# A change to a kernel

A Trainium2 kernel in Tile. Each change is traced through the code before it is run; then its result is given, and at the end why.

## The inputs

From the reference program:

~~~python
kernel_name = 'mk_sandwich_d1_jaxref_r4_2899e7'
_drawn_inputs = setup_inputs
def setup_inputs(seed: int=0):
    np.random.seed(seed)
    _w = jnp.asarray
    def _L0_attn_setup():
        import jax, jax.numpy as jnp
        import numpy as np
        B, S, DIM, HD = (64, 200, 256, 128)
        BASE = 10000.0
        def _rope(t, cos, sin):
            tr = t[..., 0::2]
            ti = t[..., 1::2]
            rr = tr * cos - ti * sin
            ri = tr * sin + ti * cos
            return jnp.stack([rr, ri], axis=-1).reshape(t.shape)
        key = jax.random.key(seed)
        ks = jax.random.split(key, 5)
        x = jax.random.normal(ks[0], (B, S, DIM), jnp.float32)
        si = DIM ** (-0.5)
        so = HD ** (-0.5)
        wq = jax.random.normal(ks[1], (HD, DIM), jnp.float32) * si
        wk = jax.random.normal(ks[2], (HD, DIM), jnp.float32) * si
        wv = jax.random.normal(ks[3], (HD, DIM), jnp.float32) * si
        wo = jax.random.normal(ks[4], (DIM, HD), jnp.float32) * so
        return {'x': x, 'wq': wq, 'wk': wk, 'wv': wv, 'wo': wo}
    _L0_attn_in = _L0_attn_setup()
    def _L0_ffn_setup():
        import jax, jax.numpy as jnp
        import numpy as np
        EPS = 1e-09
        RMS_EPS = 1e-06
        TOP_K = 2
        LOOPS = 2
        def _rmsnorm(x, w):
            var = jnp.mean(x * x, axis=-1, keepdims=True)
            return x * jax.lax.rsqrt(var + RMS_EPS) * w
        def _swiglu(x, w1, w3, w2):
            h = jax.nn.silu(x @ w1) * (x @ w3)
            return h @ w2
        key = jax.random.key(seed)
        ks = jax.random.split(key, 5)
        B, S, D, F, E = (4, 512, 256, 512, 8)
        z = jax.random.normal(ks[0], (B, S, D), dtype=jnp.float32)
        norm_w = jnp.ones((D,), dtype=jnp.float32)
        router_w = jax.random.normal(ks[1], (D, E), dtype=jnp.float32) * 0.02
        w1 = jax.random.normal(ks[2], (E, D, F), dtype=jnp.float32) * 0.02
        w3 = jax.random.normal(ks[3], (E, D, F), dtype=jnp.float32) * 0.02
        w2 = jax.random.normal(ks[4], (E, F, D), dtype=jnp.float32) * 0.02
        return {'z': z, 'norm_w': norm_w, 'router_w': router_w, 'w1': w1, 'w3': w3, 'w2': w2}
    _L0_ffn_in = _L0_ffn_setup()
    _d = {'L0_attn_x': _L0_attn_in['x'], 'L0_attn_wq': _L0_attn_in['wq'], 'L0_attn_wk': _L0_attn_in['wk'], 'L0_attn_wv': _L0_attn_in['wv'], 'L0_attn_wo': _L0_attn_in['wo'], 'L0_ffn_norm_w': _L0_ffn_in['norm_w'], 'L0_ffn_router_w': _L0_ffn_in['router_w'], 'L0_ffn_w1': _L0_ffn_in['w1'], 'L0_ffn_w3': _L0_ffn_in['w3'], 'L0_ffn_w2': _L0_ffn_in['w2']}
    _x0 = _d['L0_attn_x']
    _d['L0_attn_x'] = jax.random.normal(jax.random.fold_in(jax.random.key(seed), 1), (2, 2048, 256), dtype=_x0.dtype)
    del _x0
    return _d
def setup_inputs(seed=0):
    import zlib
    import numpy as np
    out = dict(_drawn_inputs(seed))
    spreads = {'L0_ffn_norm_w': (1.0, 0.6)}
    factors = {'L0_ffn_router_w': 4.253, 'L0_ffn_w1': 3.705, 'L0_ffn_w3': 3.655, 'L0_ffn_w2': 3.656}
    for name, (base, spread) in spreads.items():
        noise = np.random.default_rng([zlib.crc32(name.encode()), seed]).standard_normal(out[name].shape)
        drawn = base * np.exp(spread * noise) if base else spread * noise
        out[name] = jnp.asarray(drawn.astype(out[name].dtype))
    for name, factor in factors.items():
        out[name] = (out[name] * factor).astype(out[name].dtype)
    return out
~~~

## The kernel

This version passes the check below. Parts that the changes do not touch are left out, as marked.

~~~python
import itertools
import math
from contextlib import ExitStack
import concourse.bass as bass
import concourse.tile as tile
from concourse import mybir
from concourse._compat import with_exitstack
from concourse.masks import make_identity
F32 = mybir.dt.float32
I32 = mybir.dt.int32
BF16 = mybir.dt.bfloat16
AF = mybir.ActivationFunctionType
ALU = mybir.AluOpType
AX = mybir.AxisListType
PSUM = bass.MemoryType.PSUM
DRAM = bass.MemoryType.DRAM
P = 128
G = 4
# ... lines 19 to 21 left out
LOOPS = 2
TOP_K = 2
# ... lines 24 to 40 left out
):
    nc = tc.nc
    ctx.enter_context(tc.manual_schedule())
    B, S, D = x.shape
    HD = wq.shape[0]
    E, _, F = w1.shape
    ND = D // P
    NF = F // P
    TB = G * P
    NT = S // P
# ... lines 51 to 53 left out
    T = B * NT
    NX = TOP_K * T + E - 1
    SPLIT = NT + 2
    GROUPS = ((0, SPLIT), (SPLIT, T))
    NM = max(t1 - t0 for t0, t1 in GROUPS)
    FULL = TOP_K * SPLIT
    WHOLE = FULL - (E - 1)
    Z = D + E
    WE = 2 * ND * F + NF * Z
    R = D + 1
    xb = x.rearrange("b s d -> (b s) d").rearrange("(n t p) d -> n p t d", t=G, p=P)
# ... lines 65 to 68 left out
    const = ctx.enter_context(tc.tile_pool(name="const", bufs=1, **left))
    wpool = ctx.enter_context(tc.tile_pool(name="experts", bufs=1, **left))
    small = ctx.enter_context(tc.tile_pool(name="small", bufs=4, **left))
    dram = ctx.enter_context(tc.tile_pool(name="scratch", bufs=1, space=DRAM))
    bigs = [ctx.enter_context(ExitStack()) for _ in range(B)]
    x1d = [
        dram.tile([P, 2, D], F32, name=f"x1d{i}", tag=f"x1d{i}") for i in range(T // 2)
    ]
    given = [
        dram.tile([(NX + 2 * T) * P, Z if l < LOOPS - 1 else D], F32, name=f"given{l}", tag=f"given{l}")
        for l in range(LOOPS)
# ... lines 80 to 86 stand in the diff
    nc.gpsimd.memset(neg_half, -0.5)
# ... lines 88 to 96 stand in the diff
    column = const.tile([P, P], F32, name="column")
    low = const.tile([P, 1], F32, name="low")
    high = const.tile([P, TOP_K, T], F32, name="high")
    def constants():
        nc.gpsimd.affine_select(
            out=before,
            in_=ones[:, :P],
            pattern=[[1, P]],
# ... lines 105 to 107 left out
            channel_multiplier=-1,
        )
# ... lines 110 to 119 stand in the diff
            k = [n for _, n in what["pattern"]]
            if len(k) == 3:
# ... lines 122 to 127 left out
        numbers(spare, pattern=[[P, NX]], base=0, channel_multiplier=1)
        numbers(first_row, pattern=[[P, NX]], base=0, channel_multiplier=0)
        numbers(column, pattern=[[1, P]], base=0, channel_multiplier=0)
# ... lines 131 to 137 stand in the diff
    csum = const.tile([P, E], F32, name="csum")
    woT = const.tile([P, D + E], F32, name="woT")
    mvs = const.tile([P, 3, T, 2], F32, name="mvs")
# ... lines 141 to 153 left out
    def ln_stats(src, n, kept=None):
        st = small.tile([P, G, 6], F32, tag="ln_st", name="ln_st")
        if kept is None:
            mv = small.tile([P, G, 2], F32, tag="ln_mv", name="ln_mv")
            rstd = small.tile([P, G], F32, tag="ln_rstd", name="ln_rstd")
        else:
            k, t0 = kept
            mv = mvs[:, k, t0 : t0 + n, :]
            rstd = rds[:, k, t0 : t0 + n]
        for t in range(n):
            nc.vector.bn_stats(st[:, t, :], src[:, t, :])
            nc.vector.bn_aggr(mv[:, t, :], st[:, t, :])
        rsqrt(rstd[:, :n], mv[:, :n, 1], LN_EPS)
        return mv, rstd
# ... lines 168 to 195 left out
    def load_blocks(dst, rows, i, n, engines=(nc.sync,) * 4):
        w = D // 4
        return [
            engines[b].dma_start(
                out=dst[32 * b : 32 * (b + 1), :].rearrange("t (a d) -> t a d", d=w),
                in_=rows[i * P : (i + n) * P, b * w : (b + 1) * w].rearrange(
                    "(a t) d -> t a d", t=32
                ),
            )
            for b in range(4)
        ]
    def turn_blocks(dst, src):
        n = dst.shape[1]
        nc.vector.transpose(
# ... lines 210 to 216 stand in the diff
            self.loop, self.g, self.other = loop, g, other
            self.t0, t1 = GROUPS[g]
            self.n = t1 - self.t0
            self.ts = slice(self.t0, t1)
# ... lines 221 to 227 stand in the diff
            if 2 * i < self.n:
                nc.sync.dma_start(
# ... lines 230 to 232 left out
                self.loaded += 1
# ... lines 234 to 251 stand in the diff
            return gains[:, loop, k, t : t + 1]
        def add_first(self, loop, i, y):
# ... lines 254 to 266 stand in the diff
            def col(a):
                return a.rearrange("p (t o) -> p t o", o=1).to_broadcast(full)
            def one(tag):
                return rpool.tile([P, NM], F32, tag=tag, name=tag)[:, :n]
# ... lines 271 to 301 left out
        def logits(self):
            n = self.n
            last = self.loop - 1
# ... lines 305 to 309 left out
            y = {i: self.load_given(last, i, nc.sync) for i in range(2)}
            yield SLOT
            ms = rpool.tile([P, NM], F32, tag="fl_sd", name="ms")[:, :n]
# ... lines 313 to 325 stand in the diff
                        lg[:, part, :],
                        self.z[:, part, D:Z],
                        rms[:, part].rearrange("p (t o) -> p t o", o=1).to_broadcast([P, w, E]),
# ... lines 329 to 338 stand in the diff
                        ms[:, part], rms[:, part], 1.0 / D, RMS_EPS, ALU.mult, ALU.add
                    )
                    nc.gpsimd.tensor_tensor(rms[:, part], ms[:, part], neg_half[:, :w], ALU.pow)
# ... lines 342 to 347 left out
                if 0 <= i - 1 < n // 2:
# ... lines 349 to 358 stand in the diff
            full = [P, E, self.n]
            m = rpool.tile([P, 1, NM], F32, tag=f"{tag}_m", name=f"{tag}_m")[:, :, : self.n]
            km = rpool.tile([P, 1, NM], F32, tag="km", name="km")[:, :, : self.n]
            oh = self.tile_(f"{tag}_oh")
# ... lines 363 to 369 stand in the diff
            return m, oh
        def route(self, pool, tag):
            n = self.n
            full = [P, E, n]
# ... lines 374 to 395 left out
            for k, m in enumerate((m1, m2)):
# ... lines 397 to 407 stand in the diff
                cumf, ones[:, : E * n], pc[:, 1, :], 0.0, ALU.mult, ALU.add
# ... lines 409 to 414 left out
            def small_(tag):
                return rpool.tile([P, E, 1], F32, tag=tag, name=tag)
            first, num = small_("first"), small_("num")
            nc.vector.memset(first[:, 0:1, 0], 0.0)
            nc.vector.tensor_copy(first[:, 1:, 0], cum[:, : E - 1, n - 1])
            nc.vector.tensor_tensor(num[:, :, 0], cum[:, :, n - 1], first[:, :, 0], ALU.subtract)
            yield 3
# ... lines 422 to 439 stand in the diff
            )
# ... lines 441 to 489 left out
            nc.vector.tensor_tensor(self.at, self.at, self.within, ALU.subtract)
            self.end = end
# ... lines 492 to 505 stand in the diff
            nc.vector.tensor_reduce(count, past, AX.X, ALU.add)
            yield
            if self.g == 0:
                self.count = which = count
# ... lines 510 to 516 stand in the diff
                nc.vector.tensor_mul(count, count, ge)
# ... lines 518 to 521 left out
                of = self.other.count[:, WHOLE:]
# ... lines 523 to 526 left out
            clip = row("clip")
            nc.vector.tensor_scalar_min(clip, which, float(E - 1))
# ... lines 529 to 564 stand in the diff
                            a[:, :, t : t + c]
# ... lines 566 to 575 left out
                    one, two = (numbers[:, :, :c, v, :] for v in range(2))
                    nc.vector.tensor_tensor(one, spread_(self.at, w), same(tiles), ALU.is_equal)
                    nc.vector.tensor_tensor(
# ... lines 579 to 587 stand in the diff
                acc = self.acc[:, :, :WHOLE]
            else:
                acc = self.acc
# ... lines 591 to 593 left out
            def row(tag, kind=F32):
                return rpool.tile([P, NX - WHOLE], kind, tag=tag, name=tag)[:, :m]
            number, more, some = row("number"), row("more"), row("some")
            nc.vector.scalar_tensor_tensor(
# ... lines 598 to 633 stand in the diff
                nc.scalar.activation(
                    to[:, t, :],
                    z[:, t, :],
                    AF.Identity,
                    bias=nb[:, t : t + 1],
# ... lines 639 to 708 stand in the diff
                    rhs=self.z[:, 2 * i : 2 * i + 2, :D],
# ... lines 710 to 757 stand in the diff
            self.loop, self.i = loop, i
            self.turn = turns[loop][0 if i < WHOLE else 1]
            self.first = self.second = None
        def row(self, table):
            i = self.i - self.turn.lo
            return table[:, i : i + 1]
        def gather(self):
            k = self.i % 2
            if k == 0:
                self.xg = spool.tile([P, 2, R], F32, tag="xg", name="xg", bufs=2)
            else:
                self.xg = self.before.xg
            i = nc.gpsimd.indirect_dma_start(
# ... lines 771 to 773 left out
                in_offset=bass.IndirectOffsetOnAxis(ap=self.row(self.turn.token), axis=0),
            )
# ... lines 776 to 790 stand in the diff
        def turned(self):
            self.xT = fp.tile([P, ND, P], F32, tag="xT", name="xT", bufs=3)
            turn_blocks(self.xT, self.xb)
        def hidden(self):
# ... lines 795 to 797 left out
            p1 = ps_h.tile([P, F], F32, tag="p1", name="p1")
            p3 = ps_h.tile([P, F], F32, tag="p3", name="p3")
# ... lines 800 to 809 left out
            self.a = fp.tile([P, F], F32, tag="a", name="a")
# ... lines 811 to 817 stand in the diff
            else:
# ... lines 819 to 825 stand in the diff
                    out=gb[32 * b : 32 * (b + 1)].rearrange("t k (a d) -> t (k a) d", d=w),
                    in_=self.gd[:, b * w : (b + 1) * w].rearrange("(a t) d -> t a d", t=32),
# ... lines 828 to 834 stand in the diff
            w = Z if self.loop < LOOPS - 1 else D
            for f in range(NF):
                o = 2 * A + f * Z
                nc.tensor.matmul(
# ... lines 839 to 842 left out
                    stop=(f == NF - 1),
                )
# ... lines 845 to 851 stand in the diff
                out_offset=bass.IndirectOffsetOnAxis(ap=self.row(self.turn.to), axis=0),
# ... lines 853 to 860 left out
    jobs = [Job(l, i) for l in range(LOOPS) for i in range(NX)]
    NJ = len(jobs)
# ... lines 863 to 865 left out
        jobs[m].before = jobs[m - 1]
# ... lines 867 to 869 left out
    def fetch_rows(m, rest=()):
# ... lines 871 to 892 left out
        if kept <= min(m + AHEAD + 1, NJ - 1):
            keep()
# ... lines 895 to 904 stand in the diff
    loaded = 0
    hold = [
        bigs[b].enter_context(tc.tile_pool(name=f"seq{b}", bufs=1, **(left if b else right)))
# ... lines 908 to 911 left out
    with tc.tile_pool(name="proj1", bufs=1, **left) as p1, tc.tile_pool(
        name="proj", bufs=2, **left
    ) as pp, tc.tile_pool(name="proj_t", bufs=3, space=PSUM) as ps_t, tc.tile_pool(
# ... lines 915 to 922 left out
        xs = []
# ... lines 924 to 945 left out
        held = {}
# ... lines 947 to 972 left out
                tp = ps_t.tile([P, G, P], F32, tag="tp", name="tp_h")
# ... lines 974 to 1017 left out
                tp = ps_t.tile([P, G, P], F32, tag="tp", name="tp_qk")
# ... lines 1019 to 1027 left out
            tp = ps_t.tile([P, 3, P], F32, tag="tp", name="tp_w")
# ... lines 1029 to 1049 left out
                tp = ps_t.tile([P, ND, P], F32, tag="tp", name="tp_wo")
# ... lines 1051 to 1053 left out
                tp = ps_t.tile([P, 2, E], F32, tag="tp", name="tp_wr")
# ... lines 1055 to 1069 left out
    QG = 2
# ... lines 1071 to 1074 left out
    with tc.tile_pool(name="prob", bufs=9, **left) as pprob, tc.tile_pool(
        name="probT", bufs=4, **left
    ) as ppt, tc.tile_pool(name="att", bufs=2, **left) as pa, tc.tile_pool(
        name="att_s", bufs=NKC + 1, space=PSUM
    ) as ps_s, tc.tile_pool(name="att_t", bufs=2, space=PSUM) as ps_t, tc.tile_pool(
        name="att_o", bufs=1, space=PSUM
    ) as ps_o:
        sc, nms, s4s, prs, pts, pos, ys = {}, {}, {}, {}, {}, {}, {}
        pw = bigs[0].enter_context(tc.tile_pool(name="turned", bufs=1, **right))
# ... lines 1084 to 1094 left out
            ps = ps_t.tile([P, NF, E], F32, tag="tp", name="tp_e")
# ... lines 1096 to 1143 left out
            tp = ps_t.tile([P, 2, QG, P], F32, tag="tp", name="tp_p")
# ... lines 1145 to 1167 left out
        def leave(p):
# ... lines 1169 to 1177 left out
            for i in range(QG):
                nc.vector.tensor_reduce(rs[:, i : i + 1], s4s.pop(QG * p + i), AX.X, ALU.add)
            nc.vector.reciprocal(rs, rs)
# ... lines 1181 to 1187 stand in the diff
            nc.sync.dma_start(out=xr, in_=x2[p])
            for i in range(QG):
                py = (
                    ps_r.tile([P, Z], F32, tag="r", name="py_l")
# ... lines 1192 to 1227 left out
            yield
            nc.sync.dma_start(out=zrows(0, p), in_=y[:, :, :R])
# ... lines 1230 to 1236 stand in the diff
            if 0 <= u - NKC < NS * NP:
                exponents(u - NKC)
            p, a = divmod(u - LEAD, NS)
            if 0 <= p < NP:
                transposes(p, a)
            for gen in list(leaving):
# ... lines 1243 to 1257 stand in the diff
            if a == 0 and 0 < p <= NP:
                values(p - 1, NS - 1)
                leaving.append(leave(p - 1))
                next(leaving[-1])
                if p == NP // B:
                    bigs[0].close()
                    rpool = ctx.enter_context(tc.tile_pool(name="route", bufs=1, **right))
                    spool = ctx.enter_context(tc.tile_pool(name="rows", bufs=2, **right))
# ... lines 1266 to 1278 left out
            elif a == 5 and 0 <= p - 1 < E:
                next(scaling)
# ... lines 1281 to 1330 stand in the diff
def _rope_tables(seq, hd):
# ... lines 1332 to 1358 left out
    _, seq, _ = inputs["L0_attn_x"].shape
# ... lines 1360 to 1371 left out
~~~

## The check

Each version is built for the chip and then run in the instruction-level simulator with its race detector on. The run must end, and the outputs must be finite and agree with the reference within bounds. A version can fail by a data race, a semaphore race, a deadlock, NaN or inf, wrong values, a read of memory that it has not written, or a refusal by the build. The simulator fills memory that was never written with NaN and refuses most reads of bytes that still belong to an earlier tile. Tile gives a tile its slot at its first write; tiles of one tag take their slots in the order in which the code first writes them, while other ready work may be reordered; a deadlock over slots is found when the kernel is built.

## Change 1, to the kernel above

~~~diff
--- before.py
+++ after.py
@@ -80,7 +80,7 @@
     ]
     zd = [dram.tile([T * P, R], F32, name=f"zd{l}", tag=f"zd{l}") for l in range(LOOPS)]
     def zrows(l, i):
-        return zd[l][2 * i * P : 2 * (i + 1) * P, :].rearrange("(t p) d -> p t d", p=P)
+        return zd[l][2 * i * P : 2 * (i + 1) * P, :].rearrange("(p t) d -> p t d", p=P)
     ident = const.tile([P, P], F32, name="ident")
     make_identity(nc, ident)
     neg_half = const.tile([P, NM], F32, name="neg_half")
@@ -88,9 +88,7 @@
     ones = const.tile([P, max(P, E * NM)], F32, name="ones")
     nc.gpsimd.memset(ones, 1.0)
     before = const.tile([P, P], F32, name="before")
-    order = const.tile([P, E, NM], F32, name="order")
-    steps = const.tile([P, E, NM], F32, name="steps")
-    tiles_i = const.tile([P, NX, E], F32, name="tiles_i")
+    order = const.tile([P, E, 1], F32, name="order")
     index = const.tile([P, E], F32, name="index")
     spare = const.tile([P, NX], F32, name="spare")
     first_row = const.tile([P, NX], F32, name="first_row")
@@ -110,10 +108,6 @@
         for e in range(E):
             nc.gpsimd.memset(order[:, e, :], float(E - e))
             nc.gpsimd.memset(index[:, e : e + 1], float(e))
-        for t in range(NM):
-            nc.gpsimd.memset(steps[:, :, t], float(t * P))
-        for i in range(NX):
-            nc.gpsimd.memset(tiles_i[:, i, :], float(i))
         def numbers(dst, **what):
             n = dst.shape[1]
             i = yw.rearrange("p t e -> p (t e)")[:, :n].bitcast(I32)
@@ -131,7 +125,7 @@
         numbers(low, pattern=[[1, 1]], base=1, channel_multiplier=1)
         numbers(
             high.rearrange("p k t -> p (k t)"),
-            pattern=[[2, TOP_K], [4, T // 2], [1, 2]],
+            pattern=[[1, TOP_K], [4, T // 2], [2, 2]],
             base=0,
             channel_multiplier=0,
         )
@@ -210,7 +204,8 @@
             out=dst.rearrange("p c (a t) -> p a c t", t=32),
             in_=src.rearrange("p (a c d) -> p a c d", a=4, c=n),
         )
-    SLOT, HALF = 14, 7
+    SLOT, HALF = 16, 8
+    STEP = 4
     sent = [[] for _ in range(LOOPS)]
     class Turn:
         def __init__(self, loop, g, other=None):
@@ -221,7 +216,8 @@
             self.token = self.to = None
             self.lo, self.hi = (0, FULL + E - 1) if g == 0 else (WHOLE, NX)
         def rows_(self, l):
-            self.z = fp.tile([P, NM, Z], F32, tag="z", name="z", bufs=1)[:, : self.n, :]
+            z = fp.tile([P, NM, Z], F32, tag="z", name="z", bufs=1)
+            self.z, self.spare = z[:, : self.n, :], z[:, self.n :, :D]
             self.loaded, self.of_loop = 0, l
         def load(self):
             i = self.loaded
@@ -234,18 +230,21 @@
         def load_given(self, loop, i, engine, y=None):
             w = given[loop].shape[1]
             if y is None:
-                y = fp.tile([P, 4, Z], F32, tag="given", name="given", bufs=3)[:, :, :w]
+                y = fp.tile([P, 4, Z], F32, tag="given", name="given", bufs=4)[:, :, :w]
             r = NX * P + 4 * P * (self.t0 // 2 + i)
-            j = engine.dma_start(
-                out=y, in_=given[loop][r : r + 4 * P, :].rearrange("(a p) d -> p a d", p=P)
-            )
-            tc.declare_no_dep(
-                j.ins,
-                group=f"sent{loop}",
-                keep=[k.ins for k in sent[loop][: self.hi]],
-                reason="rows of the other group",
-            )
-            tc.add_to_no_dep_group(f"taken{loop}", j.ins)
+            rows = given[loop][r : r + 4 * P, :].rearrange("(p a) d -> p a d", p=P)
+            parts = [(y, rows)]
+            if isinstance(y, list):
+                parts = [(part, rows[:, 2 * t : 2 * t + 2, :]) for t, part in enumerate(y)]
+            for part, of in parts:
+                j = engine.dma_start(out=part, in_=of)
+                tc.declare_no_dep(
+                    j.ins,
+                    group=f"sent{loop}",
+                    keep=[k.ins for k in sent[loop][: self.hi]],
+                    reason="rows of the other group",
+                )
+                tc.add_to_no_dep_group(f"taken{loop}", j.ins)
             return y
         def gain(self, loop, i, k, t):
             t += self.t0 + 2 * i
@@ -254,13 +253,16 @@
             w = y.shape[2]
             for t in range(2):
                 z = self.z[:, 2 * i + t, :w]
-                nc.scalar.mul(y[:, 2 + t, :], y[:, 2 + t, :], self.gain(loop, i, 1, t))
+                second = y[:, 2 * t + 1, :]
+                nc.scalar.mul(second, second, self.gain(loop, i, 1, t))
                 nc.vector.scalar_tensor_tensor(
-                    z, y[:, t, :], self.gain(loop, i, 0, t), z, ALU.mult, ALU.add
+                    z, y[:, 2 * t, :], self.gain(loop, i, 0, t), z, ALU.mult, ALU.add
                 )
         def add_second(self, i, y):
             z = self.z[:, 2 * i : 2 * i + 2, : y.shape[2]]
-            nc.gpsimd.tensor_tensor(z, z, y[:, 2:, :], ALU.add)
+            nc.gpsimd.tensor_tensor(
+                z, z, y.rearrange("p (t k) d -> p t k d", k=2)[:, :, 1, :], ALU.add
+            )
         def first_logits(self):
             n, ts = self.n, self.ts
             full = [P, n, E]
@@ -313,13 +315,15 @@
             rms = rpool.tile([P, NM], F32, tag="fl_sh", name="rms")[:, :n]
             lg = self.lg.rearrange("p e t -> p t e")
             done, part, store = 0, None, []
-            for i in range(n // 2 + 5 + 3):
-                if store:
-                    j = store.pop(0)
+            for i in range(n // 2 + 5):
+                if i + 2 < n // 2:
+                    y[i + 2] = self.load_given(last, i + 2, nc.sync)
+                for j in store:
                     nc.sync.dma_start(
                         out=zrows(self.loop, self.t0 // 2 + j),
                         in_=self.z[:, 2 * j : 2 * j + 2, :R],
                     )
+                store = []
                 if part is not None:
                     w = part.stop - part.start
                     nc.vector.tensor_tensor(
@@ -329,10 +333,10 @@
                         ALU.mult,
                     )
                     nc.vector.tensor_copy(self.z[:, part, D], rms[:, part])
-                    store += range(part.start // 2, part.stop // 2)
+                    store = range(part.start // 2, part.stop // 2)
                     part = None
-                if 0 <= i - 4 < n // 2 and ((i - 4) % 3 == 2 or i - 4 == n // 2 - 1):
-                    part = slice(done, 2 * (i - 3))
+                if 0 <= i - 3 < n // 2 and ((i - 3) % 3 == 2 or i - 3 == n // 2 - 1):
+                    part = slice(done, 2 * (i - 2))
                     done = part.stop
                     w = part.stop - part.start
                     nc.vector.tensor_scalar(
@@ -349,10 +353,8 @@
                     self.add_second(i - 1, y.pop(i - 1))
                 if i < n // 2:
                     self.add_first(last, i, y[i])
-                    if i + 2 < n // 2:
-                        y[i + 2] = self.load_given(last, i + 2, nc.sync)
-                yield 10 if i < n // 2 else 2
-            assert not store and part is None
+                yield 9 if i < n // 2 else HALF
+            assert not store and part is None and not y
         def tile_(self, tag):
             return rpool.tile([P, E, NM], F32, tag=tag, name=tag)[:, :, : self.n]
         def first_of_largest(self, s, tag):
@@ -363,7 +365,7 @@
             nc.vector.tensor_reduce(m[:, 0, :], s.rearrange("p e t -> p t e"), AX.X, ALU.max)
             nc.vector.tensor_tensor(oh, s, m.to_broadcast(full), ALU.is_equal)
             yield 3
-            nc.vector.tensor_mul(oh, oh, order[:, :, : self.n])
+            nc.vector.tensor_mul(oh, oh, order.to_broadcast(full))
             nc.vector.tensor_reduce(km[:, 0, :], oh.rearrange("p e t -> p t e"), AX.X, ALU.max)
             nc.vector.tensor_tensor(oh, oh, km.to_broadcast(full), ALU.is_equal)
             yield 4
@@ -397,11 +399,11 @@
                 nc.vector.tensor_mul(
                     gains[:, self.loop, k, self.ts], m[:, 0, :], den[:, 0, :]
                 )
-            yield 2
+            yield 5
             pc = pool.tile([P, 2, E * NM], F32, tag=tag, name="pc")[:, :, : E * n]
             nc.tensor.matmul(pc[:, 0, :], lhsT=before, rhs=ch, start=True, stop=True)
             nc.tensor.matmul(pc[:, 1, :], lhsT=ones[:, :P], rhs=ch, start=True, stop=True)
-            yield 3
+            yield 6
             cumf = rpool.tile([P, E * NM], F32, tag="cum", name="cum")[:, : E * n]
             cum = cumf.rearrange("p (e t) -> p e t", e=E)
             nc.vector.tensor_tensor_scan(
@@ -422,18 +424,17 @@
             more, tiles = self.tile_("sco2"), small_("tiles")
             end, off, thr, to = small_("end"), small_("off"), small_("thr"), small_("to")
             rest = small_("rest")
+            steps = (
+                first_row[:, :n].rearrange("p (o t) -> p o t", o=1).to_broadcast(full)
+            )
             if self.g == 0:
                 nc.vector.tensor_scalar_add(rest, num, -float(P))
-                nc.vector.tensor_tensor(
-                    more, rest.to_broadcast(full), steps[:, :, :n], ALU.is_ge
-                )
+                nc.vector.tensor_tensor(more, rest.to_broadcast(full), steps, ALU.is_ge)
             else:
                 nc.vector.scalar_tensor_tensor(
                     rest, num, -float(P), self.other.over, ALU.add, ALU.add
                 )
-                nc.vector.tensor_tensor(
-                    more, rest.to_broadcast(full), steps[:, :, :n], ALU.is_gt
-                )
+                nc.vector.tensor_tensor(more, rest.to_broadcast(full), steps, ALU.is_gt)
             nc.vector.tensor_reduce(tiles[:, :, 0], more, AX.X, ALU.add)
             nc.vector.tensor_tensor_scan(
                 end[:, :, 0], ones[:, :E], tiles[:, :, 0], 0.0, ALU.mult, ALU.add
@@ -492,14 +493,15 @@
             yield 3
         def tables(self):
             w = self.hi - self.lo
-            where = tiles_i[:, self.lo : self.hi, :]
+            where = first_row[:, self.lo : self.hi]
             def row(tag):
                 return rpool.tile([P, NX - WHOLE + 1], F32, tag=tag, name=tag)[:, :w]
             past = rpool.tile([P, NX - WHOLE + 1, E], F32, tag="past", name="past")[:, :w]
             count, which = row(f"count{self.g}"), row("which")
+            nc.vector.tensor_scalar_mul(self.end, self.end, float(P))
             nc.vector.tensor_tensor(
                 past,
-                where,
+                where.rearrange("p (t o) -> p t o", o=1).to_broadcast([P, w, E]),
                 self.end.rearrange("p e o -> p o e").to_broadcast([P, w, E]),
                 ALU.is_ge,
             )
@@ -510,7 +512,7 @@
             else:
                 ge = row("ge")
                 nc.vector.tensor_scalar(
-                    which, where[:, :, 0], self.other.shared[:, 0, :], None, ALU.subtract
+                    which, where, 1.0 / P, self.other.shared[:, 0, :], ALU.mult, ALU.subtract
                 )
                 nc.vector.tensor_single_scalar(ge, which, float(E), ALU.is_ge)
                 nc.vector.tensor_tensor(count, count, which, ALU.subtract)
@@ -529,36 +531,44 @@
             self.expert = rpool.tile([P, w], I32, tag=f"expert{self.g}", name="expert")
             nc.vector.tensor_copy(self.expert, clip)
             yield
-        def lists(self, pool, tag):
+        def lists(self, pool, tag, keep):
             n, w, C = self.n, self.hi - self.lo, 3
             tables = self.tables()
             wide = NX - WHOLE + 1
             tiles = first_row[:, self.lo : self.hi]
             self.acc = rpool.tile([P, 2, wide], F32, tag=f"list{self.g}", name="list")[:, :, :w]
-            made = None
-            for t in range(0, n + C, C):
-                if made is not None:
-                    rows, numbers, c = made
-                    ps = pool.tile([P, 2, wide], F32, tag=tag, name="ps_l")[:, :, :w]
+            parts = -(-n // C)
+            made = {}
+            ps = None
+            for h in range(parts + (3 if keep else 2)):
+                if keep and h - 3 == parts - 1:
+                    nc.vector.tensor_copy(self.acc, ps)
+                i = h - 2
+                if 0 <= i < parts:
+                    rows, numbers, c = made.pop(i)
+                    if not keep or i == 0:
+                        ps = pool.tile([P, 2, wide], F32, tag=tag, name="ps_l")[:, :, :w]
                     pairs = [(k, j) for k in range(TOP_K) for j in range(c)]
                     for k, j in pairs:
                         nc.tensor.matmul(
                             ps,
                             lhsT=rows[:, k, j, :],
                             rhs=numbers[:, k, j],
-                            start=((k, j) == pairs[0]),
-                            stop=((k, j) == pairs[-1]),
+                            start=((k, j) == pairs[0] and (not keep or i == 0)),
+                            stop=((k, j) == pairs[-1] and (not keep or i == parts - 1)),
                         )
-                    if t == C:
-                        nc.vector.tensor_copy(self.acc, ps)
-                    else:
-                        nc.vector.tensor_add(self.acc, self.acc, ps)
-                    made = None
-                c = min(C, n - t)
-                if c > 0:
-                    rows = rpool.tile([P, TOP_K, C, P], BF16, tag="rows", name="rows", bufs=2)
+                    if not keep:
+                        yield STEP
+                        if i == 0:
+                            nc.vector.tensor_copy(self.acc, ps)
+                        else:
+                            nc.vector.tensor_add(self.acc, self.acc, ps)
+                if h < parts:
+                    t = h * C
+                    c = min(C, n - t)
+                    rows = rpool.tile([P, TOP_K, C, P], BF16, tag="rows", name="rows", bufs=3)
                     numbers = rpool.tile(
-                        [P, TOP_K, C, 2, wide], BF16, tag="numbers", name="numbers", bufs=2
+                        [P, TOP_K, C, 2, wide], BF16, tag="numbers", name="numbers", bufs=3
                     )[:, :, :, :, :w]
                     def spread_(a, size):
                         return (
@@ -579,9 +589,11 @@
                         two, one, spread_(high[:, :, self.ts], w), ALU.mult
                     )
                     nc.vector.tensor_scalar_mul(one, one, low)
-                    made = rows, numbers, c
-                next(tables, None)
-                yield 8
+                    made[h] = rows, numbers, c
+                    next(tables, None)
+                    yield 8 if keep else STEP
+                else:
+                    yield HALF
             for _ in tables:
                 pass
             if self.g == 0:
@@ -598,36 +610,45 @@
                 number, acc[:, 1, :], float(P), acc[:, 0, :], ALU.mult, ALU.add
             )
             nc.vector.tensor_scalar(more, number, -1.0, 0.0, ALU.add, ALU.max)
-            self.token, in_pair = row(f"token{self.g}", I32), row("in_pair", I32)
+            nc.vector.tensor_single_scalar(some, acc[:, 0, :], 0.0, ALU.is_gt)
+            self.token, part, of = (row(tag, I32) for tag in (f"token{self.g}", "part", "of"))
             nc.vector.tensor_copy(self.token, more)
-            nc.vector.tensor_single_scalar(in_pair, self.token, 2 * P - 1, ALU.bitwise_and)
+            nc.vector.tensor_scalar(
+                part, self.token, P - 1, 2, ALU.bitwise_and, ALU.logical_shift_left
+            )
+            nc.vector.tensor_scalar(
+                of, self.token, 7, 3, ALU.logical_shift_right, ALU.bitwise_and
+            )
+            yield 5
+            nc.vector.tensor_tensor(part, part, of, ALU.bitwise_or)
+            nc.vector.tensor_single_scalar(
+                self.token, self.token, 4 * P * (T // 2 - 1), ALU.bitwise_and
+            )
+            nc.vector.tensor_tensor(self.token, self.token, part, ALU.bitwise_or)
+            nc.vector.tensor_copy(number, self.token)
             nc.vector.tensor_single_scalar(
                 self.token, self.token, 1, ALU.logical_shift_right
             )
-            nc.vector.tensor_single_scalar(
-                self.token, self.token, T * P - 2 * P, ALU.bitwise_and
-            )
-            nc.vector.tensor_tensor(self.token, self.token, in_pair, ALU.bitwise_or)
-            yield 4
-            nc.vector.tensor_single_scalar(some, acc[:, 0, :], 0.0, ALU.is_gt)
             nc.vector.scalar_tensor_tensor(
-                number, number, float(NX * P - 1), some, ALU.add, ALU.mult
+                number, number, float(NX * P), some, ALU.add, ALU.mult
             )
             nc.vector.tensor_tensor(
                 number, number, spare[:, self.lo : self.lo + m], ALU.max
             )
             self.to = row(f"to{self.g}", I32)
             nc.vector.tensor_copy(self.to, number)
-            yield 4
-        def before(self, pool, tag):
+            yield 5
+        def before(self, pool, tag, keep=True):
             self.lg = rpool.tile([P, E, NM], F32, tag="lg", name="lg")[:, :, : self.n]
             if self.loop == 0:
                 yield from self.first_logits()
             else:
                 yield from self.logits()
             yield from self.route(pool, tag)
-            yield from self.lists(pool, tag)
-        def out_(self, i, z, x1, mv, rstd):
+            yield from self.lists(pool, tag, keep)
+        def out_(self, i, z, x1, pool=False):
+            mv, rstd = ln_stats(z, 2)
+            yield
             nb = ln_bias(mv, rstd, 2)
             to = self.z[:, 2 * i : 2 * i + 2, :D]
             for t in range(2):
@@ -639,70 +660,80 @@
                     scale=rstd[:, t : t + 1],
                 )
             yield
-            nc.vector.tensor_tensor(to, to, x1, ALU.add)
+            (nc.gpsimd if pool else nc.vector).tensor_tensor(to, to, x1, ALU.add)
             yield
             nc.sync.dma_start(out=ob[self.t0 // 2 + i], in_=to)
-            yield
         def load_x1(self, i, x1=None):
             if x1 is None:
                 x1 = fp.tile([P, 2, D], F32, tag="x1", name="x1", bufs=3)
             nc.sync.dma_start(out=x1, in_=x1d[self.t0 // 2 + i])
             return x1
-        def fetch(self):
+        def fetch(self, cost):
             self.rows_(self.loop)
             for _ in range(self.n // 2):
                 self.load()
-                yield HALF
+                yield cost
         def finish(self):
             n = self.n // 2
             y, x1, ends = {}, {}, []
-            for h in range(2 * n + 8):
+            for h in range(2 * n + 9):
                 for end in list(ends):
                     if next(end, True):
                         ends.remove(end)
+                i, odd = divmod(h - 7, 2)
+                if not odd and 0 <= i < n:
+                    ends.append(self.out_(i, self.z[:, 2 * i : 2 * i + 2, :D], x1.pop(i)))
+                    next(ends[-1])
                 i, odd = divmod(h - 5, 2)
                 if not odd and 0 <= i < n:
-                    z = self.z[:, 2 * i : 2 * i + 2, :D]
-                    ends.append(self.out_(i, z, x1.pop(i), *ln_stats(z, 2)))
-                i, odd = divmod(h - 3, 2)
-                if not odd and 0 <= i < n:
                     self.add_second(i, y.pop(i))
-                i, odd = divmod(h - 2, 2)
+                    x1[i] = self.load_x1(i)
+                i, odd = divmod(h - 4, 2)
                 if not odd and 0 <= i < n:
                     self.add_first(self.loop, i, y[i])
-                    x1[i] = self.load_x1(i)
                 i, odd = divmod(h, 2)
                 if not odd and i < n:
                     y[i] = self.load_given(self.loop, i, nc.sync)
-                yield 9
+                yield 7
             assert not ends
         def ready(self):
-            yield from self.fetch()
-            self.x1 = []
+            yield from self.fetch(5)
+            self.x1, self.diagonals = [], []
             for i in range(self.n // 2):
                 if i < 3:
                     x1 = None
-                elif i < 6:
-                    x1 = spool.tile([P, 2, D], F32, tag="xb", name="x1_b", bufs=3)
+                elif i < 5:
+                    x1 = self.spare[:, 2 * i - 6 : 2 * i - 4, :]
                 else:
+                    while loaded < NJ:
+                        yield HALF
                     x1 = spool.tile([P, 2, R], F32, tag="xg", name="x1_g", bufs=2)[:, :, :D]
                 self.x1.append(self.load_x1(i, x1))
-                yield HALF
+                for t in (2 * i, 2 * i + 1):
+                    if t < 9:
+                        d = (
+                            rpool.tile([P, 3, P], F32, tag="rows", name="diagonal", bufs=3)
+                            if t % 3 == 0
+                            else d
+                        )
+                        one = d[:, t % 3, :]
+                    else:
+                        d = (
+                            rpool.tile([P, 2, P], F32, tag="numbers", name="diagonal_n", bufs=3)
+                            if t % 2 == 1
+                            else d
+                        )
+                        one = d[:, 1 - t % 2, :]
+                    nc.gpsimd.tensor_scalar_mul(one, ident, self.gain(self.loop, 0, 0, t))
+                    self.diagonals.append(one)
+                yield 5
         def last(self):
             n = self.n // 2
-            y, sums, diagonals, ends = {}, {}, {}, []
+            sums, ends = [], []
             engines = (nc.sync, nc.scalar)
-            def diagonal(i):
-                d = fp.tile([P, 4, P], F32, tag="g", name="diagonal", bufs=3)
-                for k in range(2):
-                    for t in range(2):
-                        nc.gpsimd.tensor_scalar_mul(
-                            d[:, 2 * k + t, :], ident, self.gain(self.loop, i, k, t)
-                        )
-                diagonals[i] = d
-            def state(i):
-                pool, tag = ((ps_h, "p1"), (ps_h, "p3"), (ps_r, "r"))[i % 3]
-                sums[i] = pool.tile([P, 2, D], F32, tag=tag, name="sum")
+            for i in range(n):
+                pool, tag = ((ps_h, "p1"), (ps_h, "p3"))[i % 2] if i < 6 else (ps_r, "r")
+                sums.append(pool.tile([P, 2, D], F32, tag=tag, name="sum"))
                 nc.tensor.matmul(
                     sums[i],
                     lhsT=ident,
@@ -710,48 +741,50 @@
                     start=True,
                     stop=False,
                 )
-            for i in range(min(n, 3)):
-                diagonal(i)
-            for i in range(min(n, 6)):
-                state(i)
+            y = []
             for i in range(n):
-                if i < 3:
-                    b = None
+                if i < 4:
+                    part = None
                 elif i < 6:
-                    b = fp.tile([P, 4, D], F32, tag="gb", name="given_b", bufs=3)
+                    part = fp.tile([P, 4, D], F32, tag="gb", name="given_b", bufs=2)
                 else:
-                    b = fp.tile([P, 4, D], F32, tag="given", name="given", bufs=3)
-                y[i] = self.load_given(self.loop, i, engines[i % 2], b)
+                    part = [
+                        fp.tile([P, 2, D], F32, tag="g", name="given_g", bufs=2)
+                        for _ in range(2)
+                    ]
+                part = self.load_given(self.loop, i, engines[i % 2], part)
+                if i < 6:
+                    part = [part[:, :2, :], part[:, 2:, :]]
+                y.append(part)
             for i in range(n + 5):
                 for end in list(ends):
                     if next(end, True):
                         ends.remove(end)
-                if 0 <= i - 1 < n:
-                    z = sums.pop(i - 1)
-                    ends.append(self.out_(i - 1, z, self.x1[i - 1], *ln_stats(z, 2)))
                 if i < n:
-                    if i >= 6:
-                        state(i)
-                    part, d = y.pop(i), diagonals.pop(i)
                     for t in range(2):
-                        for k in range(2):
+                        second = y[i][t][:, 1, :]
+                        nc.scalar.mul(second, second, self.gain(self.loop, i, 1, t))
+                    for t in range(2):
+                        for k, lhs in enumerate((self.diagonals[2 * i + t], ident)):
                             nc.tensor.matmul(
                                 sums[i][:, t, :],
-                                lhsT=d[:, 2 * k + t, :],
-                                rhs=part[:, 2 * k + t, :],
+                                lhsT=lhs,
+                                rhs=y[i][t][:, k, :],
                                 start=False,
                                 stop=(t == 1 and k == 1),
                             )
-                    if i + 3 < n:
-                        diagonal(i + 3)
+                    ends.append(self.out_(i, sums[i], self.x1[i], i % 2 == 1))
+                    next(ends[-1])
             assert not ends
     turns = []
     for loop in range(LOOPS):
         first = Turn(loop, 0)
         turns.append((first, Turn(loop, 1, first)))
     A = ND * F
-    AHEAD = 3
-    GATHER = 6
+    AHEAD = 4
+    GATHER = 7
+    TURN = 2
+    BACK = 4
     LAG = 5
     class Job:
         def __init__(self, loop, i):
@@ -776,15 +809,21 @@
             nc.gpsimd.memset(small.tile([1, 1], F32, tag="gap", name="gap"), 0.0)
         def keep(self, other):
             n = 1 if other is None else 2
-            self.xs = dram.tile([2 * P, R], F32, tag="xs", name="xs", bufs=4)
-            nc.sync.dma_start(
-                out=self.xs[: n * P, :].rearrange("(a p) d -> p a d", p=P), in_=self.xg[:, :n, :]
-            )
+            self.xs = dram.tile([P, 2, R], F32, tag="xs", name="xs", bufs=4)
+            nc.sync.dma_start(out=self.xs[:, :n, :], in_=self.xg[:, :n, :])
         def load(self, other):
             n = 1 if other is None else 2
             xb = spool.tile([P, 2, D], F32, tag="xb", name="xb", bufs=3)
-            rms = spool.tile([P, 2, 1], F32, tag="rms", name="rms", bufs=6)
-            load_blocks(xb[:, :n, :].rearrange("p a d -> p (a d)"), self.xs, 0, n)
+            rms = spool.tile([P, 2, 1], F32, tag="rms", name="rms", bufs=8)
+            w = D // 4
+            for b in range(4):
+                for k in range(n):
+                    nc.sync.dma_start(
+                        out=xb[32 * b : 32 * (b + 1), k, :].rearrange("t (a d) -> t a d", d=w),
+                        in_=self.xs[:, k, b * w : (b + 1) * w].rearrange(
+                            "(a t) d -> t a d", t=32
+                        ),
+                    )
             nc.gpsimd.tensor_copy(rms[:, :n, :], self.xg[:, :n, D:])
             for k, job in enumerate((self, other)[:n]):
                 job.xb, job.rms = xb[:, k, :], rms[:, k, :]
@@ -811,7 +850,7 @@
             nc.scalar.activation(self.a, p1, AF.Silu, scale=self.rms)
             self.p3 = p3
         def gate(self):
-            g = fp.tile([P, F], F32, tag="g", name="g", bufs=3)
+            g = fp.tile([P, F], F32, tag="g", name="g")
             nc.vector.tensor_tensor(g, self.a, self.p3, ALU.mult)
             if self.second is None:
                 gd = self.first.gd
@@ -819,7 +858,7 @@
                 gd = self.gd = dram.tile([2 * P, F], F32, tag="gd", name="gd", bufs=5)
             nc.sync.dma_start(out=gd[:P] if self.second is not None else gd[P:], in_=g)
         def hidden_back(self):
-            gb = fp.tile([P, 2, F], F32, tag="gb", name="gb", bufs=3)
+            gb = fp.tile([P, 2, F], F32, tag="gb", name="gb")
             w = F // 4
             for b in range(4):
                 nc.sync.dma_start(
@@ -828,7 +867,7 @@
                 )
             self.gb, self.second.gb = gb[:, 0, :], gb[:, 1, :]
         def turn_hidden(self):
-            self.gT = fp.tile([P, NF, P], F32, tag="gT", name="gT", bufs=2)
+            self.gT = fp.tile([P, NF, P], F32, tag="gT", name="gT", bufs=3)
             turn_blocks(self.gT, self.gb)
         def mix(self):
             py = ps_y.tile([P, Z], F32, tag="y", name="py")
@@ -845,7 +884,7 @@
             self.py = py[:, :w]
         def give(self):
             w = self.py.shape[1]
-            y = fp.tile([P, Z], F32, tag="y", name="y", bufs=4)[:, :w]
+            y = fp.tile([P, Z], F32, tag="y", name="y", bufs=3)[:, :w]
             nc.scalar.mul(y, self.py, self.rms)
             i = nc.gpsimd.indirect_dma_start(
                 out=given[self.loop],
@@ -895,10 +934,10 @@
         for _ in range(2):
             if gathered <= min(m + GATHER, NJ - 1):
                 gather()
-        if loaded <= min(m + 2, NJ - 1):
+        if loaded <= min(m + TURN + 1, NJ - 1):
             while jobs[loaded].turn.to is None or jobs[min(loaded + 1, NJ - 1)].turn.to is None:
                 next(rest)
-            while loaded <= min(m + 2, NJ - 1):
+            while loaded <= min(m + TURN + 1, NJ - 1):
                 gather()
                 keep()
                 load()
@@ -1181,7 +1220,7 @@
             yield
             if late:
                 xr = fp.tile([P, QG, D], F32, tag="x1", name="xr_l", bufs=3)
-                y = fp.tile([P, 4, Z], F32, tag="given", name="y_l", bufs=3)[:, :QG, :]
+                y = fp.tile([P, 4, Z], F32, tag="given", name="y_l", bufs=4)[:, :QG, :]
             else:
                 xr = pa.tile([P, QG, D], F32, tag="xr", name="xr", bufs=1)
                 y = pa.tile([P, QG, Z], F32, tag="y", name="y")
@@ -1230,7 +1269,7 @@
         WHEN = {3: (0, 1), 4: (2, 3), 5: (4,), 6: (5,), 7: (6,)}
         leaving = []
         rpool = spool = None
-        first = turns[0][0].before(ps_t, "tp")
+        first = turns[0][0].before(ps_t, "tp", keep=False)
         credit = 0
         ahead = iter(range(-GATHER, 0))
         for u in range(NS * NP + LEAD + 1):
@@ -1243,15 +1282,14 @@
                 if next(gen, True):
                     leaving.remove(gen)
             if (p, a) >= (ROUTED + 1, 1):
-                credit = min(credit, 0) + 3.5
+                credit = min(credit, 0) + STEP
                 while credit > 0:
                     took = next(first, None)
                     if took is None:
                         break
                     credit -= took
                 if credit > 0:
-                    m = next(ahead, None)
-                    if m is not None:
+                    for m in itertools.islice(ahead, 1):
                         fetch_rows(m)
             if u < NS * NP:
                 score(u)
@@ -1281,50 +1319,50 @@
         assert len(leaving) == 1 and next(first, None) is None and next(ahead, None) is None
     bigs[1].close()
     fp = ctx.enter_context(tc.tile_pool(name="ffn", bufs=2, **right))
-    ps_h = ctx.enter_context(tc.tile_pool(name="ffn_h", bufs=2, space=PSUM))
-    ps_y = ctx.enter_context(tc.tile_pool(name="ffn_y", bufs=2, space=PSUM))
-    ps_r = ctx.enter_context(tc.tile_pool(name="ffn_r", bufs=2, space=PSUM))
+    ps_h = ctx.enter_context(tc.tile_pool(name="ffn_h", bufs=3, space=PSUM))
+    ps_y = ctx.enter_context(tc.tile_pool(name="ffn_y", bufs=1, space=PSUM))
+    ps_r = ctx.enter_context(tc.tile_pool(name="ffn_r", bufs=1, space=PSUM))
     credit = 0
     def advance(beside, size):
         nonlocal credit
         credit = min(credit, 0) + size
         while credit > 0:
             credit -= next(beside, credit)
-    def slot(m, beside):
+    def slot(m, beside, size):
         if 0 <= m - 1 < NJ:
             jobs[m - 1].gate()
+        if m % 2 == 0 and 0 <= m - 2 < NJ:
+            jobs[m - 2].hidden_back()
+        if 0 <= m - BACK < NJ:
+            jobs[m - BACK].turn_hidden()
         if 0 <= m - LAG - 1:
             jobs[m - LAG - 1].give()
-        if 0 <= m - LAG < NJ:
-            jobs[m - LAG].turn_hidden()
         fetch_rows(m, beside)
-        if m + 1 < NJ:
-            jobs[m + 1].turned()
-        advance(beside, HALF)
+        if m + TURN < NJ:
+            jobs[m + TURN].turned()
+        advance(beside, size / 2)
         if m < NJ:
             jobs[m].hidden()
         if 0 <= m - LAG < NJ:
             jobs[m - LAG].mix()
-        if m % 2 == 0 and 0 <= m - 2 < NJ:
-            jobs[m - 2].hidden_back()
-        advance(beside, HALF)
+        advance(beside, size / 2)
     (a0, b0), (a1, b1) = turns
     begin = LAG + 2
     plan = {
-        0: itertools.chain((4 for _ in leaving[0]), b0.before(ps_r, "r")),
-        a0.hi - 1 + begin - a1.n // 2: a1.before(ps_r, "r"),
-        NX - 1 + begin - b1.n // 2: b1.before(ps_r, "r"),
-        NX + a1.hi - 1 + begin - a1.n // 4: itertools.chain(
-            a1.fetch(), a1.finish(), b1.ready()
-        ),
+        0: (itertools.chain((4 for _ in leaving[0]), b0.before(ps_r, "r")), 11),
+        a0.hi - 1 + begin - a1.n // 2: (a1.before(ps_r, "r"), SLOT),
+        NX - 1 + begin - b1.n // 2: (b1.before(ps_r, "r"), SLOT),
+        NX + a1.hi - 1 + begin - 2 * a1.n // 2 : (a1.fetch(SLOT), SLOT),
+        NX + a1.hi - 1 + begin: (itertools.chain(a1.finish(), b1.ready()), SLOT),
     }
-    beside = iter(())
-    jobs[0].turned()
+    beside, size = iter(()), SLOT
+    for m in range(TURN):
+        jobs[m].turned()
     for m in range(NJ + LAG + 1):
         if m in plan:
             assert next(beside, None) is None
-            beside = plan[m]
-        slot(m, beside)
+            beside, size = plan[m]
+        slot(m, beside, size)
     for _ in beside:
         pass
     b1.last()
~~~

### Trace

1. Hunks in order.
 - `zrows`: `(t p)` becomes `(p t)`.
 - `order` shrinks to `[P,E,1]`; `steps` and `tiles_i` go. `high` takes pattern `[[1,TOP_K],[4,T//2],[2,2]]`.
 - `SLOT, HALF` become 16, 8, and `STEP` is added. `z` gains a `spare` view.
 - `load_given` reads `(p a)`, may take a list of parts, and `given` gets 4 buffers. `add_first`/`add_second` use index 2t+k.
 - `logits` is retimed. `route` and `tables` use `first_row`, with `end` scaled by P.
 - `lists` gets `keep` and 3 buffers; the token arithmetic is new.
 - `out_`, `finish`, `ready` and `last` are rebuilt. `AHEAD`, `GATHER`, `TURN` and `BACK` change; `xs` becomes `[P,2,R]`.
 - Buffer counts: `g` 2, `gb` 2, `gT` 3, `y` 3. PSUM pools: `ps_h` 3, `ps_y` 1, `ps_r` 1. `plan` carries sizes.

2. Constants: B=2, NT=16, T=32, NX=71, SPLIT=18, FULL=36, WHOLE=29. Group 0 has n=18 and `hi`=43; group 1 has n=14. NJ=142, D=256, Z=264, R=257.

3. Do the token numbers agree with the new DRAM layouts?
 - `high[k,2i+t]` = 4i+2t+k, so `more` = 512i+256t+128k+p.
 - `part` = (token & 127)<<2 = 4p. `of` = (token>>7)&3 = 2t+k. The mask 4·128·15 = 7680 keeps 512i.
 - The OR gives 512i+4p+2t+k, and `number` copies it. The shift by 1 then gives 256i+2p+t.
 - `zrows(l,i)` puts (p,t) at 256i+2p+t, which is equal. `load_given` reads NX·P+512i+4p+a, and `number + NX*P` writes with a=2t+k.
 - The old -1 is gone because the number is now zero-based. An empty place has `some`=0 and falls to `spare`.
 - `add_first` takes 2t as k=0 and 2t+1 as k=1; `add_second` takes `[:, :, 1, :]`. The layouts agree. Values up to 63 and 128 in the lists are exact in bf16.

4. Does `first_row` replace `steps` and `tiles_i`?
 - It holds 128·i, equal to `steps` for t<n. In `tables`, `nc.vector.tensor_scalar_mul(self.end, self.end, float(P))` scales the other side.
 - `which` uses `1.0 / P`, an exact power of two, then subtracts `shared`. Some lines behind the scaling are left out, so a later use of `self.end` cannot be checked; no printed line reads it again.

5. `lists` with `keep`: parts=6 for n=18.
 - At h=0,1 only production runs. At h=2 part 0 starts with `start=True`; h=7 is part 5 with stop; h=8 copies, and range(9) ends there.
 - For n=14, parts=5, h reaches 7 and the copy is at 7-3=4. One open group in the "r" bank, with nothing else in "r" meanwhile.
 - At h, part h-2 is consumed before h is produced, so three buffers suffice.
 - Without `keep`, `ps` stays in a "tp" slot over one `yield STEP` in the attention phase. Could the other slot starve? Per round credit is 4, so about one round passes, with one `transposes` tile. `tp_e` comes only for p<8, and `rpool`, which this generator needs, opens at p=8.
 - The transposes' copies and `leave`'s tiles are left out. The `pc` tile was already held across a yield. No cycle is visible.

6. `logits` retiming.
 - At the load of y[i+2], y[i-1], y[i], y[i+1] live: four slots.
 - Part at i covers up to tile i-3, while `add_second` at i handles i-1. The squares in lines 342 to 347 are left out; stage i-2 would fit, and their index cannot be read.
 - Last part at i=n/2+2, multiply at n/2+3, store at n/2+4, the last trip. The assert holds.

7. Slot pipeline.
 - `turned(m+2)` then `hidden(m)`: xT m, m+1, m+2 fill 3 buffers.
 - Pair j: gate(j+1) and `hidden_back(j)` at slot j+2, `turn_hidden` at j+4 and j+5, the third gb at j+6. Two suffice.
 - `mix(j)` at j+5 and `give(j)` at j+6 before the next mix: one `ps_y` bank suffices.
 - PSUM banks: 6+1+1 = 8, the limit.
 - `xg` with 2 buffers: gather bound m+7, load m+3, keep m+5. All move by one against m+6, m+2, m+4, and the prefetch starts at -7. By these bounds alone, the emission order inside `fetch_rows` would be the passing one, displaced by a slot.
 - `xs`: `[:, k, b*w:...]` split `(a t)` gives partition 32a+t, as before, and for n=1 only k=0 is read.

8. Timing of reads of `given`.
 - Plan 40: a1; if the hidden loads cost SLOT, nine take m=40 to 48, and `load_given` comes at 49. Job 42 gives at 48, so `sent[0][:43]` is complete.
 - If the hidden cost is HALF, SLOT/HALF keeps the old ratio, so the schedule stands as it was.
 - a1.fetch at 71+43-1+7-18 = 102. `finish` at 120 follows job 113's give at 119.
 - b1.before, from 70, is forced on by job 100's load at m=97, so the assert at 102 is met.

9. `finish`: load at h=2i, add_first 2i+4, add_second 2i+5, stats 2i+7. Last stats 2n+5, DMA at 2n+8, the last trip. y: three live. `ends` empties.

10. `ready`, n=7 pairs.
 - x1: three in "x1", two in `spare` (tiles 14 to 17 of an 18-tile z), two in "xg" once `loaded` reaches NJ, which happens by m=138. The generator cannot spin for ever.
 - Diagonals: t 0 to 8 in three "rows" tiles of 1536 bytes, equal to 2·3·128·2. t 9 to 13 in three "numbers" tiles of 1024 bytes, within 2·3·2·43·2 = 1032. b1's lists are done by then.

11. `last`.
 - Sums: p1 0,2,4, p3 1,3,5, r 6, each one bank. `lhsT=ident` starts the bank; later matmuls add to columns with set bits, as the Trainium skill's PSUM page describes.
 - First choices use the gain diagonal; second ones are scaled on ScalarE and use `ident`.
 - Parts: given 4, gb 2, two g tiles of 2 KiB. The GpSimd add takes only SBUF operands, `to` and x1, so the ban on PSUM is kept.

12. Space.
 - fp: given +4224, gT +2048, g -2048, gb -4096, y -1056: a net fall. rpool grows about 2.6 KiB, against 3.3 KiB removed from const. No overflow.
 - `ps_r` of one bank: `py_l` in `leave` must be read before the next i; the reader is left out, and the two could clash only there.

13. Weighing: renumbering, slot lives and trip counts all close. The riskiest access is `load_given` under `declare_no_dep`, closed by `keep=[k.ins for k in sent[loop][: self.hi]]` with all 43 gives sent by slot 48. Residual doubts are the hidden squares stage, `leave` with one "r" bank, and the held "tp" slot. The forecast is a pass.

Verdict before the run: it passes the check (chance of passing: 75 in 100).

### Result

The version passed the check.

## Why change 1 passed

A near version deadlocked:

~~~text
DeadlockException: Deadlock detected!
Tile g_12237 (needed by I-12238, InstTensorTensor from kernel.py::852) is waiting for a slot of tag 'g' (without tag= or offset=, a tile's tag is its name) of pool 'ffn' (bufs=2); all of that tag's slots are held by g_12150, g_12193.
Tile x1_g_12145 (needed by I-12146, InstDMACopy from kernel.py::669) is waiting for a slot of tag 'xg' of pool 'rows' (bufs=2); all of that tag's slots are held by x1_g_12140, xg_12040.
Tile a_12308 (needed by I-12309, InstActivation from kernel.py::848) is waiting for a slot of tag 'a' (without tag= or offset=, a tile's tag is its name) of pool 'ffn' (bufs=2); all of that tag's slots are held by a_12230, a_12271.
[cut]
~~~

From that version to this one:

~~~diff
--- before.py
+++ after.py
@@ -126,5 +126,5 @@
         numbers(
             high.rearrange("p k t -> p (k t)"),
-            pattern=[[2, TOP_K], [4, T // 2], [1, 2]],
+            pattern=[[1, TOP_K], [4, T // 2], [2, 2]],
             base=0,
             channel_multiplier=0,
@@ -706,4 +706,6 @@
                     x1 = self.spare[:, 2 * i - 6 : 2 * i - 4, :]
                 else:
+                    while loaded < NJ:
+                        yield HALF
                     x1 = spool.tile([P, 2, R], F32, tag="xg", name="x1_g", bufs=2)[:, :, :D]
                 self.x1.append(self.load_x1(i, x1))
~~~

The weakest place was `ready()`, which borrows tag "xg" (`bufs=2`) for `x1_g` tiles at i = 5 and 6. These are read only in `last()`, after every job, so a slot taken this way does not come back while jobs run. The jobs' own `xg` tiles need those two slots until `keep()` and `load()` have read them.

The line that keeps it right is `while loaded < NJ:` with `yield HALF`. The last `load()` has then been issued, so no later job writes an `xg`, and every reader that frees one stands ahead of the borrowing DMA.

The near version lacked those two lines; its other difference, the pattern of `high`, changes values and takes no slot. Its message has x1_g_12145 waiting while x1_g_12140 and xg_12040 hold both slots. Likely, that `nc.sync.dma_start` stood on the sync queue before a DMA that had to read xg_12040, and the blocked queue also kept `gate()`'s DMA from freeing "g", with "a" stuck behind it. The message is cut, so the closing edge is not shown.

The rule, from the message and the code: a slot frees only when its tile's readers are done, so under `manual_schedule` a wait for a slot that only those readers can free must not precede them on their own queue.

The earlier kernel lent "xg" only to i = 6, with i = 3 to 5 in "xb".

On a chip. No chip run of this version is shown, and a pass in the simulator leaves that open.

The trace in hindsight. The forecast was right. Step 10 decided it: "two in "xg" once `loaded` reaches NJ, which happens by m=138" names the guard, and 141 ≤ m+3 gives 138. It checked only that the generator ends, not what taking "xg" early would block; step 13 then ranked `load_given` as riskiest.

Step 8 is false in "job 100's load at m=97": the loop also tests `jobs[min(loaded + 1, NJ - 1)]`, so `loaded` = 99 forces b1's lists by m = 96 at the latest. The conclusion for 102 stands.

Steps 4, 6 and 12 left doubts on unseen lines (`self.end`, the squares, `py_l`), and step 5 assumed NP in "opens at p=8" and left the held "tp" slot open. The pass settles these for the simulator.

To carry over. When tiles that live to the end of a kernel borrow a tag from a rotating pipeline, check that the pipeline's last tile of that tag has had its readers issued before the first borrowing write that can block their queue.
